# A change to a kernel

A Trainium2 kernel in Tile. Each change is traced through the code before it is run; then its result is given, and at the end why.

## The kernel

This version passes the check below. Parts that the changes do not touch are left out, as marked.

~~~python
import math
from contextlib import ExitStack
import concourse.bass as bass
import concourse.tile as tile
from concourse import mybir
from concourse.bass import ts
from concourse.masks import make_identity
from concourse._compat import with_exitstack
F32 = mybir.dt.float32
BF16 = mybir.dt.bfloat16
I32 = mybir.dt.int32
U8 = mybir.dt.uint8
AF = mybir.ActivationFunctionType
ALU = mybir.AluOpType
AX = mybir.AxisListType
PSUM = bass.MemoryType.PSUM
P = 128
FMAX = 3.4028234663852886e38
MAGIC = 12582912.0
LN_EPS = 1e-5
LAG = 30.0
RMS_EPS = 1e-8
QUANT_EPS = 1e-5
# ... lines 24 to 46 left out
):
    nc = tc.nc
    _, NL, D = x.shape
    NX = latent_ctx.shape[1]
    DH = q_gamma.shape[0]
    H = D // DH
    NPAIR = H * DH // P
    ND = D // P
    HID = w1.shape[0]
    NH = HID // P
    NQB = NL // P
    G = 256
    QPG = G // P
    NG = NL // G
    QW = 512
    NU = NL // QW
    NSUB = QW // P
# ... lines 64 to 66 left out
    out_t = out.rearrange("o (n p) d -> p (o n) d", p=P)
    NCB = (NX + P - 1) // P
    NLB = NL // P
    NKB = NCB + NLB
    NK = NKB * P
    const = ctx.enter_context(tc.tile_pool(name="const", bufs=1))
    sm = ctx.enter_context(tc.tile_pool(name="sm", bufs=4))
    ident = const.tile([P, P], F32, name="ident")
    make_identity(nc, ident)
    ones = const.tile([P, P], F32, name="ones")
    nc.gpsimd.memset(ones, 1.0)
    ones16 = const.tile([P, P], BF16, name="ones16")
    nc.vector.memset(ones16, 1.0)
    neg_half = const.tile([P, 2 * H], F32, name="neg_half")
    nc.gpsimd.memset(neg_half, -0.5)
    def inverse_root(x, floor, op, rows, shape, gpsimd=nc.gpsimd):
        gpsimd.tensor_scalar(x, x, floor, None, op)
        e = neg_half[:rows, : shape[-1]] if len(shape) == 1 else neg_half[
            :rows, : shape[0] * shape[1]
        ].rearrange("p (a b) -> p a b", a=shape[0])
        gpsimd.tensor_tensor(x, x, e, ALU.pow)
    wo_sb = const.tile([P, ND, D], F32, name="wo_sb")
    bo_sb = const.tile([P, D], F32, name="bo_sb")
    w1T = const.tile([P, ND, HID], BF16, name="w1T")
    w2T = const.tile([P, NH, D], BF16, name="w2T")
    cw_sb = const.tile([P, NH, 3], F32, name="cw_sb")
    cb_sb = const.tile([P, NH], F32, name="cb_sb")
    w_mean = const.tile([P, 2], F32, name="w_mean")
    maskc = const.tile([P, NCB], F32, name="maskc")
    OFF = 16
    xq_all = const.tile([P, ND, NL + 2 * OFF], BF16, name="xq_all")
    units1 = const.tile([P, NQB], F32, name="units1")
    for edge in (OFF - 1, OFF + NL):
        nc.gpsimd.memset(xq_all[:, :, edge : edge + 1], 0.0)
    q_un = [const.tile([P, NPAIR * QW], F32, name=f"q_un{g}") for g in range(NU)]
    qT = [t.rearrange("p (j q) -> p j q", j=NPAIR) for t in q_un]
    x1 = [q_un[qb // NSUB].rearrange("p (s d) -> p s d", d=D)[:, qb % NSUB, :] for qb in range(NQB)]
    NC = QW // 32
    sel = const.tile([P, NC], F32, name="sel")
# ... lines 106 to 108 left out
    second = const.tile([P, 1], F32, name="second")
# ... lines 110 to 112 left out
    att = ExitStack()
    keys = att.enter_context(tc.tile_pool(name="keys", bufs=1))
    kT = keys.tile([P, NPAIR, NK], F32, name="kT")
    v_sb = keys.tile([P, NKB, D], F32, name="v_sb")
# ... lines 117 to 119 left out
    mxp = att.enter_context(tc.tile_pool(name="mxp", bufs=1 if behind is None else 2))
    ps_1 = ctx.enter_context(tc.tile_pool(name="ps_1", bufs=1, space=PSUM))
    ps_b = att.enter_context(tc.tile_pool(name="ps_b", bufs=3, space=PSUM))
    ps_o = att.enter_context(tc.tile_pool(name="ps_o", bufs=1, space=PSUM))
    def big(name):
        return ps_b.tile([P, 2, 512], F32, tag="big", name=name)
    def bank(name, shape, dtype=F32):
        return ps_1.tile(shape, dtype, tag="bank", name=name)
    def halves(hh):
        return slice(hh * DH, (hh + 1) * DH)
    class InOrder:
        def __init__(self, engine):
            self.engine = engine
        def __getattr__(self, name):
            def call(*args, **kwargs):
                return tc.keep_in_program_order(getattr(self.engine, name)(*args, **kwargs))
            return call
    tensor, vector = InOrder(nc.tensor), InOrder(nc.vector)
    scalar, gpsimd = InOrder(nc.scalar), InOrder(nc.gpsimd)
    units = [(g, pr) for g in range(NU) for pr in range(NPAIR)]
    looked = [NCB] if behind is not None else [*range(NCB, NKB), *range(NCB)]
    NLK = len(looked)
    mxs = {}
    if behind is not None:
        lag = const.tile([P, len(units) * NKB], F32, name="lag")
    def raw_scores(u, j, st, start=True, tensor=tensor):
        g, pr = units[u]
        for hh in range(2):
            tensor.matmul(
                st[:, hh, :], kT[halves(hh), pr, ts(j, P)], qT[g][halves(hh), pr, :],
                start=start, stop=True,
            )
    def look(u, n, free=False):
        j = looked[n]
        if n == 0:
            mxs[u] = mxp.tile([P, 2, NC, NLK], F32, tag="mxs", name="mxs")
        st = big("sa")
        raw_scores(u, j, st, tensor=nc.tensor if free else tensor)
        if j < NCB:
            sg = mxp.tile([P, 2, QW], F32, tag="sg", name="sg")
            (nc.scalar if free else scalar).activation(
                sg, st, AF.Identity, bias=maskc[:, j : j + 1]
            )
            st = sg
        (nc.vector if free else vector).tensor_reduce(
            mxs[u][:, :, :, n], st.rearrange("p h (c i) -> p h c i", i=32), AX.X, ALU.max,
            apply_transpose=True,
        )
    shifts = {}
    def column_maxima(u, vector=vector):
        m1 = sm.tile([P, 2 * NC], F32, tag="m1", name="m1", bufs=2)
        vector.tensor_reduce(
            m1, mxs.pop(u).rearrange("p h c j -> p (h c) j"), AX.X, ALU.max
        )
        m4 = sm.tile([P, 4, 2 * NC], F32, tag="m4", name="m4", bufs=2)
        vector.tensor_copy(m4, m1.unsqueeze(1).to_broadcast([P, 4, 2 * NC]))
        return m4
    def transpose_maxima(m4, tensor=tensor):
        tp = bank("tpm", [P, 2, P])
        tensor.transpose(tp[:, 0, :], m4.rearrange("p a b -> p (a b)"), ident)
        return tp
    def row_maxima(tp, vector=vector):
        nm = sm.tile([P, 32], F32, tag="nm", name="nm", bufs=2)
        hi = sm.tile([P, 32], BF16, tag="hi", name="hi", bufs=2)
        for dst in (hi, nm):
            vector.tensor_reduce(
                dst, tp[:, 0, :].rearrange("p (a i) -> p i a", a=4), AX.X, ALU.max,
                negate=True,
            )
        return tp, nm, hi
    def place_maxima(u, tp, nm, hi, vector=vector):
        val = tp[:, 1, :32]
        vector.scalar_tensor_tensor(val, hi, second, nm, ALU.mult, ALU.add)
        rows = sm.tile([P, NC, 32], BF16, tag="rows", name="rows", bufs=2)
        vector.tensor_tensor(
            rows, val.unsqueeze(1).to_broadcast([P, NC, 32]),
            sel.unsqueeze(2).to_broadcast([P, NC, 32]), ALU.mult,
        )
        shifts[u] = rows.rearrange("p c i -> p (c i)")
    with tc.tile_pool(name="pro", bufs=1, side="right") as pro, tc.tile_pool(
        name="pw", bufs=2, side="right"
    ) as pw:
# ... lines 202 to 208 left out
        def load(i):
            latent, t0, nb, rows = groups[i]
            t = pw.tile([P, 4, D], F32, tag="tok", name="tok", bufs=8)
# ... lines 212 to 221 left out
        def column(name, src):
            t = pro.tile([P, ND], F32, name=name)
            nc.scalar.dma_start(t, src.rearrange("(c p) -> p c", p=P))
            return t
        def head_column(name, src):
            t = pro.tile([P, 1], F32, name=name)
            for i in range(P // DH):
                nc.scalar.dma_start(t[i * DH : (i + 1) * DH, :], src.rearrange("(d o) -> d o", o=1))
            return t
        lg, lb = column("lg", ln_l_g), column("lb", ln_l_b)
        wkv_sb = pro.tile([P, ND, 2 * D], F32, name="wkv_sb")
        nc.scalar.dma_start(wkv_sb, w_kv.rearrange("(c p) o -> p c o", p=P))
        wq_sb = pro.tile([P, ND, D], F32, name="wq_sb")
# ... lines 235 to 237 left out
        mask8c = pro.tile([P, NCB], U8, name="mask8c")
# ... lines 239 to 249 left out
        def normalize(i):
            latent, _, nb, rows = groups[i]
            t = toks[i]
            st = pw.tile([P, 4, 6], F32, tag="st", name="st")
            mv = pw.tile([P, 4, 2], F32, tag="mv", name="mv")
            rs = pw.tile([P, 4], F32, tag="rs", name="rs")
            for b in range(nb):
                nc.vector.bn_stats(st[:rows, b, :], t[:rows, b, :])
                nc.vector.bn_aggr(mv[:rows, b, :], st[:rows, b, :])
            r, v = rs[:rows, :nb], mv[:rows, :nb, 1]
            if latent:
                nc.vector.tensor_scalar(r, v, 1.0 + LN_EPS, None, ALU.mult)
                inverse_root(r, LN_EPS * LN_EPS, ALU.add, rows, (nb,))
            else:
                nc.vector.tensor_copy(r, v)
                inverse_root(r, LN_EPS, ALU.add, rows, (nb,))
            for b in range(nb):
                nc.vector.tensor_scalar(
                    t[:rows, b, :], t[:rows, b, :], mv[:rows, b, 0:1], rs[:rows, b : b + 1],
                    ALU.subtract, ALU.mult,
                )
        feats = {}
        def to_features(i):
            latent, _, nb, rows = groups[i]
            g, b_ = (lg, lb) if latent else (xg, xb)
            n = nb * rows
            t = toks.pop(i)
            feats[i] = pw.tile([P, ND, 512], F32, tag="feat", name="feat")
            tp = big("tp")
            for c in range(ND):
                for b in range(nb):
                    nc.tensor.transpose(
                        tp[:, c, b * rows : (b + 1) * rows], t[:rows, b, ts(c, P)],
                        ident[:rows, :rows],
                    )
                nc.scalar.activation(
                    feats[i][:, c, :n], tp[:, c, :n], AF.Identity,
                    bias=b_[:, c : c + 1], scale=g[:, c : c + 1],
                )
        later = []
        def head_norm(src, nb, rows, gamma, dst, then):
            raw = pw.tile([P, 2, D], F32, tag="raw", name="raw", bufs=4)
            sq = pw.tile([P, 2, D], F32, tag="sq", name="sq")
            ss = pw.tile([P, 2, H], F32, tag="ss", name="ss", bufs=4)
# ... lines 294 to 301 left out
            def finish():
                nn = pw.tile([P, 2, D], F32, tag="nn", name="nn")
# ... lines 304 to 308 left out
                tp = ps_o.tile([P, NPAIR, 2 * P], F32, tag="ot", name="tph")
# ... lines 310 to 318 left out
        def project_kv(j, nb, rows, feat, c0):
# ... lines 320 to 330 left out
            )
        def project_q(qb, feat, c0):
            qp = bank("qp", [P, 2, D])
            for b in range(2):
                for c in range(ND):
                    nc.tensor.matmul(
                        qp[:, b, :], feat[:, c, c0 + b * P : c0 + (b + 1) * P], wq_sb[:, c, :],
                        start=(c == 0), stop=(c == ND - 1),
                    )
            g, s = divmod(qb, NSUB)
            head_norm(qp, 2, P, qg, qT[g][:, :, s * P : (s + 2) * P], lambda: None)
# ... lines 342 to 352 left out
        def fetch_weights():
            for i, w in enumerate((w1, w2)):
                src = w.rearrange("(k a p) d -> p k a d", p=P, k=2)
                for k in range(2):
                    t = pro.tile([P, 4 * D], F32, name=f"w_sb{i}{k}")
                    nc.sync.dma_start(t.rearrange("p (a d) -> p a d", d=w.shape[1]), src[:, k])
                    w_parts[i].append(t)
        def weight_steps(i):
            part = pro.tile([P, 2], F32, name=f"part{i}")
            wr = pro.tile([P, 1], F32, name=f"wr{i}")
            wi = pro.tile([P, NH * D], BF16, name=f"wi{i}")
            wm = w_mean[:, i : i + 1]
            for k, f in enumerate(w_parts[i]):
                nc.vector.tensor_reduce(
                    part[:, k : k + 1], f, AX.X, ALU.add, apply_absolute_value=True
                )
            yield
            tot = bank("tot", [P, 1])
            for k in range(2):
                nc.tensor.matmul(tot, ones, part[:, k : k + 1], start=(k == 0), stop=(k == 1))
            nc.vector.tensor_scalar(wm, tot, 1.0 / (D * HID), QUANT_EPS, ALU.mult, ALU.max)
            nc.vector.reciprocal(wr, wm)
            yield
            for k, f in enumerate(w_parts[i]):
                nc.vector.tensor_scalar(f, f, wr, MAGIC, ALU.mult, ALU.add)
                nc.vector.tensor_scalar(f, f, MAGIC + 1.0, MAGIC - 1.0, ALU.min, ALU.max)
                nc.vector.tensor_scalar(wi[:, ts(k, 4 * D)], f, -MAGIC, None, ALU.add)
                yield
            w3 = wi.rearrange("p (a d) -> p a d", d=(w1, w2)[i].shape[1])
            for k in range(ND):
                for n in range(NH):
                    if i == 0:
                        nc.sync.dma_start(w1T[:, k, ts(n, P)], w3[:, n, ts(k, P)], transpose=True)
                    else:
                        nc.sync.dma_start(w2T[:, n, ts(k, P)], w3[:, k, ts(n, P)], transpose=True)
            yield
        def first_maxima():
            for n in range(NLK):
                look(0, n, free=True)
            mx = transpose_maxima(column_maxima(0, nc.vector), nc.tensor)
            place_maxima(0, *row_maxima(mx, nc.vector), nc.vector)
        weight_work = [step for i in range(2) for step in [weight_steps(i)] * 5]
        normalize(0)
        nc.vector.tensor_scalar(qg, qg, DH ** -0.5, None, ALU.mult)
        to_features(0)
        normalize(1)
# ... lines 399 to 418 left out
        for step in weight_work:
# ... lines 420 to 423 left out
    FRONT, MID, END, LATE = range(4)
    def at(k, call, when):
        plan.setdefault((k, when), []).append(call)
    def quant_scales(amax, n, vector=nc.vector):
        vector.tensor_scalar(amax, amax, QUANT_EPS, None, ALU.max)
        sc = sm.tile([P, QPG], F32, tag="qsc", name="qsc")
        vector.reciprocal(sc[:, :n], amax)
        vector.tensor_scalar(sc[:, :n], sc[:, :n], 127.0, None, ALU.mult)
        return sc
    def product_units(amax, i):
        vector.tensor_scalar(amax, amax, w_mean[:, i : i + 1], 1.0 / 127.0, ALU.mult, ALU.mult)
    def as_rows(cols, n):
        cm = sm.tile([P, QPG, P], F32, tag="cm", name="cm", bufs=2)
        for i in range(n):
            gpsimd.tensor_scalar(cm[:, i, :], ones, cols[:, i : i + 1], None, ALU.mult)
        return cm
    def repeat_rows(tp, cm):
        for i in range(QPG):
            tensor.transpose(tp[:, i, :], cm[:, i, :], ident)
    wk = ctx.enter_context(tc.tile_pool(name="wk", bufs=1, side="right"))
    ptp = ctx.enter_context(
        tc.tile_pool(name="ptp", bufs=4 if behind is None else 6, side="right")
    )
    acp = ctx.enter_context(tc.tile_pool(name="acp", bufs=2, side="right"))
    with att:
        def scores(u, j):
            st = big("st")
            rows = shifts[u]
            for hh in range(2):
                tensor.matmul(
                    st[:, hh, :], ones16[halves(hh), :], rows[halves(hh), :],
                    start=True, stop=False,
                )
            raw_scores(u, j, st, start=False)
            return st
        def exponential(u, j, st):
            pt = ptp.tile([P, 2, QW], F32, tag="pt", name="pt")
            i = u * NKB + j
            scalar.activation(
                pt, st, AF.Exp, bias=maskc[:, j : j + 1] if j < NCB else 0.0,
                accum_out=None if behind is None else lag[:, i : i + 1],
            )
            return pt
        def attend(u, j, pt, ot, first, last):
            g, pr = units[u]
            for hh in range(2):
                h = 2 * pr + hh
                tensor.matmul(
                    ot[halves(hh), :], v_sb[:, j, h * DH : (h + 1) * DH], pt[:, hh, :],
                    start=first, stop=last,
                )
        def add_dma(dst, src, first=False):
            if first:
                gpsimd.dma_start(dst, src)
            else:
                gpsimd.dma_start(dst, src, accum_op=ALU.add)
        def add_up(b, n, pt, sums):
            if n != 1:
                add_dma(sums[(b + n // 2) % 2], pt, b < 2)
        def add_up_vector(b, pt, sums):
            if b == 0:
                vector.tensor_copy(sums[2], pt)
            else:
                vector.tensor_tensor(sums[2], sums[2], pt, ALU.add)
        def finish_unit(k, sums, dst, end):
            box = {}
            acc, acd, acv = sums
            def denominators():
                box["dn"] = bank("dn", [P, QW])
                terms = [acv, acc, acd] if end else [acc]
                for n, term in enumerate(terms):
                    for hh in range(2):
                        tensor.matmul(
                            box["dn"][halves(hh), :], ones[:, :DH], term[:, hh, :],
                            start=(n == 0), stop=(n == len(terms) - 1),
                        )
            def divide():
                vector.reciprocal(box["dn"], box["dn"])
                vector.tensor_tensor(dst, dst, box["dn"], ALU.mult)
            if not end:
                at(k + 1, lambda: add_dma(acd, acv), FRONT)
                at(k + 3, lambda: add_dma(acc, acd), FRONT)
            at(k if end else k + 5, denominators, MID)
            at(k if end else k + 5, divide, END)
        def finish_block(k, qb, oT, sub):
            box = {}
            def project_out():
                box["po"] = bank("po", [P, D])
                for c in range(ND):
                    tensor.matmul(
                        box["po"], oT[:, c, ts(sub, P)], wo_sb[:, c, :],
                        start=(c == 0), stop=(c == ND - 1),
                    )
            def residual():
                vector.tensor_tensor(x1[qb], box["po"], x1[qb], ALU.add)
                st = sm.tile([P, 6], F32, tag="st3", name="st3")
                box["mv"] = sm.tile([P, 2], F32, tag="mv3", name="mv3")
                vector.bn_stats(st, x1[qb])
                vector.bn_aggr(box["mv"], st)
            def inverse_deviation():
                inverse_root(box["mv"][:, 1:2], LN_EPS, ALU.add, P, (1,), gpsimd)
            def normalize():
                box["y"] = wk.tile([P, D], F32, tag="y", name="y")
                vector.tensor_scalar(
                    box["y"], x1[qb], box["mv"][:, 0:1], box["mv"][:, 1:2], ALU.subtract, ALU.mult
                )
                vector.tensor_reduce(
                    units1[:, qb : qb + 1], box["y"], AX.X, ALU.max, apply_absolute_value=True
                )
                box["sc"] = quant_scales(units1[:, qb : qb + 1], 1, vector)
            def quantize():
                vector.tensor_scalar(box["y"], box["y"], box["sc"][:, 0:1], None, ALU.mult)
                box["yq"] = wk.tile([P, D], BF16, tag="yq", name="yq")
                vector.tensor_scalar(box["yq"], box["y"], MAGIC, -MAGIC, ALU.add, ALU.add)
            def transpose():
                t0 = OFF + qb * P
                for c in range(ND):
                    tc.keep_in_program_order(nc.sync.dma_start(
                        xq_all[:, c, t0 : t0 + P], box["yq"][:, ts(c, P)], transpose=True
                    ))
            def unit_row():
                product_units(units1[:, qb : qb + 1], 0)
                box["cm"] = as_rows(units1[:, qb : qb + 1], 1)
            def unit_spread():
                tb = bank("tpu", [P, P])
                tensor.transpose(tb, box["cm"][:, 0, :], ident)
                scalar.copy(ib_all[:, 1 + qb * P : 1 + (qb + 1) * P], tb)
            def bias():
                gpsimd.tensor_tensor(x1[qb], x1[qb], bo_sb, ALU.add)
            for n, call in (
                (-1, bias), (0, project_out), (0, residual), (1, inverse_deviation), (2, normalize),
                (2, quantize), (2, transpose), (2, unit_row), (3, unit_spread),
            ):
                at(k + n, call, MID if call is project_out else END)
        fp = att.enter_context(tc.tile_pool(name="fp", bufs=2))
        ib_all = fp.tile([P, NL + 2], F32, name="ib_all", bufs=1)
        for edge in (0, NL + 1):
            nc.gpsimd.memset(ib_all[:, edge : edge + 1], 0.0)
        NP = NH // 2
        NC2 = NH // 2
        groups_ = [{} for _ in range(NG)]
        chunk = {}
        def hidden(s):
            g, c = s // NP, s % NP * 2
            ph = big("ph")
# ... lines 569 to 575 left out
        def dequantize(s):
            t0 = s // NP * G
            h = fp.tile([P, 2, G + 2], F32, tag="h", name="h")
            vector.tensor_tensor(
                h, chunk[s].pop("ph")[:, :, : G + 2],
                ib_all[:, t0 : t0 + G + 2].unsqueeze(1).to_broadcast([P, 2, G + 2]), ALU.mult,
            )
            chunk[s]["h"] = h
        def first_taps(s):
            c = s % NP * 2
            h = chunk[s]["h"]
            pre = fp.tile([P, 2, G], F32, tag="pre", name="pre", bufs=3)
            side = fp.tile([P, 3, G], F32, tag="side", name="side")
            chunk[s].update(pre=pre, side=side)
            for j in range(2):
                scalar.activation(
                    pre[:, j, :], h[:, j, 1 : G + 1], AF.Identity,
                    bias=cb_sb[:, c + j : c + j + 1], scale=cw_sb[:, c + j, 1:2],
                )
            scalar.activation(side[:, 0, :], h[:, 0, 0:G], AF.Copy, scale=cw_sb[:, c, 0:1])
        def second_taps(s):
            c = s % NP * 2
            h, side = chunk[s]["h"], chunk[s]["side"]
            scalar.activation(side[:, 1, :], h[:, 1, 0:G], AF.Copy, scale=cw_sb[:, c + 1, 0:1])
            scalar.activation(side[:, 2, :], h[:, 1, 2 : G + 2], AF.Copy, scale=cw_sb[:, c + 1, 2:3])
        def last_tap(s):
            c = s % NP * 2
            h, pre, side = chunk[s]["h"], chunk[s]["pre"], chunk[s]["side"]
            gpsimd.tensor_tensor(side[:, 1, :], side[:, 1, :], side[:, 2, :], ALU.add)
            vector.scalar_tensor_tensor(
                pre[:, 0, :], h[:, 0, 2 : G + 2], cw_sb[:, c, 2:3], pre[:, 0, :], ALU.mult, ALU.add
            )
            gpsimd.tensor_tensor(pre, pre, side[:, 0:2, :], ALU.add)
        def silu(s):
            g, c = s // NP, s % NP * 2
            if c % NC2 == 0:
                t = fp.tile([P, G, NC2], F32, tag="t", name="t", bufs=4)
                groups_[g].setdefault("t", []).append(t)
            t = groups_[g]["t"][-1][:, :, c % NC2 : c % NC2 + 2]
            scalar.activation(t.rearrange("p t c -> p c t"), chunk.pop(s)["pre"], AF.Silu)
        def magnitudes(g, i):
            b = groups_[g]
            m = fp.tile([P, G], F32, tag="m", name="m")
            vector.tensor_reduce(m, b["t"][i], AX.X, ALU.max, apply_absolute_value=True)
            if i:
                vector.tensor_tensor(m, m, b["m"], ALU.max)
            b["m"] = m
        def columns(g):
            b = groups_[g]
            b["tp"] = bank("tpa", [P, QPG, P])
            for i in range(QPG):
                tensor.transpose(b["tp"][:, i, :], b["m"][:, ts(i, P)], ident)
        def scales(g):
            b = groups_[g]
            b["unit"] = sm.tile([P, QPG], F32, tag="am2", name="am2")
            vector.tensor_reduce(b["unit"], b.pop("tp"), AX.X, ALU.max)
            sc = quant_scales(b["unit"], QPG, vector)
            b["cm"] = as_rows(sc, QPG)
            product_units(b["unit"], 1)
        def rounding(g):
            b = groups_[g]
            tb = bank("tpb", [P, QPG, P])
            repeat_rows(tb, b.pop("cm"))
            for t in b["t"]:
                vector.tensor_tensor(
                    t, t, tb.rearrange("p i t -> p (i t)").unsqueeze(2).to_broadcast([P, G, NC2]),
                    ALU.mult,
                )
            b["hq"] = fp.tile([P, G, NH], BF16, tag="hq", name="hq", bufs=1)
            for i, t in enumerate(b["t"]):
                vector.tensor_scalar(b["hq"][:, :, ts(i, NC2)], t, MAGIC, -MAGIC, ALU.add, ALU.add)
        def product(g, i):
            b = groups_[g]
            if i == 0:
                b["py"] = big("py")[:, :QPG, :D]
            for c in range(NH):
                tensor.matmul(
                    b["py"][:, i, :], b["hq"][:, ts(i, P), c], w2T[:, c, :],
                    start=(c == 0), stop=(c == NH - 1),
                )
        def residual_out(g):
            b = groups_[g]
            for i in range(QPG):
                qb = g * QPG + i
                res = fp.tile([P, D], F32, tag="res", name="res")
                vector.scalar_tensor_tensor(
                    res, b["py"][:, i, :], b["unit"][:, i : i + 1], x1[qb], ALU.mult, ALU.add
                )
                nc.sync.dma_start(out_t[:, qb, :], res)
        def feed_forward(g, k, pace):
            for n in range(NP):
                s, t = g * NP + n, k + n * pace
                for m, call in (
                    (-1, hidden), (0, dequantize), (0, first_taps), (1, second_taps), (1, last_tap),
                    (3, silu),
                ):
                    at(t + m, lambda call=call, s=s: call(s), LATE)
                if n % 2:
                    at(t + 4, lambda n=n: magnitudes(g, n // 2), LATE)
            t = k + (NP - 1) * pace
            for m, call in (
                (5, columns), (5, scales), (6, rounding), (7, lambda g: product(g, 0)),
                (8, lambda g: product(g, 1)), (9, residual_out),
            ):
                at(t + m, lambda call=call: call(g), LATE)
        assert NKB == 29 and NCB == 13
        beats = [[NCB + i, i] for i in range(NCB)] + [list(range(2 * NCB, NKB))]
        NB = len(beats)
        AHEAD = NCB - 3 if NLK > 1 else 1
        pts = {}
        def unit_beat(k):
            u, b = divmod(k, NB)
            return (u, b, beats[b]) if u < len(units) else (u, b, [])
        for j in beats[0]:
            pts[0, j] = exponential(0, j, scores(0, j))
        for g, k in enumerate((43, 67, 75, 95, 103, 118, 126, 134)):
            feed_forward(g, k, 2)
        oT = mx = ot = sums = None
        for k in range(len(units) * NB):
            u, b, blocks = unit_beat(k)
# ... lines 696 to 698 left out
            if b == 0:
                if pr == 0:
                    oT = wk.tile([P, NPAIR, QW], F32, tag="oT", name="oT", bufs=2)
                ot = ps_o.tile([P, QW], F32, tag="ot", name="ot")
                sums = [
                    acp.tile([P, 2, QW], F32, tag=t, name=t) for t in ("acc", "acd", "acv")
                ]
            for call in plan.pop((k, FRONT), []):
                call()
            for n, j in enumerate(blocks):
                add_up(b, n, pts[u, j], sums)
            for j in following:
                pts[v, j] = exponential(v, j, scores(v, j))
            if ahead:
                for n in range(NLK):
# ... lines 714 to 719 left out
            for n, j in enumerate(blocks):
                attend(u, j, pts[u, j], ot, (b, n) == (0, 0), (b, n) == (NB - 1, 2))
            if b == NB - 1:
                vector.tensor_copy(oT[:, pr, :], ot)
            for call in plan.pop((k, END), []):
                call()
            add_up_vector(b, pts[u, blocks[1]], sums)
            for j in blocks:
                del pts[u, j]
            if ahead and b == AHEAD + 1:
                place_maxima(u + 1, *row_maxima(transpose_maxima(mx)))
            if b == NB - 1:
                finish_unit(k + 1, sums, oT[:, pr, :], not ahead)
                if pr == NPAIR - 1:
                    nc.sync.dma_start(
                        q_un[g].rearrange("p (s d) -> p s d", d=D), x_t[:, ts(g, NSUB), :]
                    )
                    for sub in range(NSUB):
                        finish_block(
                            k + 8 + 2 * sub if ahead else k + 2 + sub, g * NSUB + sub, oT, sub
                        )
            for call in plan.pop((k, LATE), []):
                call()
        while plan:
# ... lines 744 to 747 left out
    if behind is not None:
        worst = sm.tile([P, 1], F32, tag="worst", name="worst")
        nc.vector.tensor_reduce(worst, lag, AX.X, ALU.max)
        nc.vector.tensor_scalar(worst, worst, math.exp(LAG), None, ALU.is_gt)
        many = bank("many", [P, 1])
        nc.tensor.matmul(many, ones, worst, start=True, stop=True)
        nc.vector.tensor_copy(behind, many)
@with_exitstack
def kernel_body(ctx: ExitStack, tc: tile.TileContext, *args: bass.AP):
    flags = ctx.enter_context(tc.tile_pool(name="flags", bufs=1))
    behind = flags.tile([P, 1], I32, name="behind")
    layer(tc, *args, behind)
    count = tc.nc.values_load(behind[0:1, 0:1], min_val=0, max_val=P)
    with tc.If(count > 0):
        layer(tc, *args, None)
_INS = [
# ... lines 764 to 768 left out
_OUTS = [((1, 2048, 256), 'float32')]
def kernel(**inputs):
# ... lines 771 to 777 left out
    for name in _INS:
        a = _np.ascontiguousarray(inputs[name])
        arrays[f"in_{name}_dram"] = a
        args.append(nc.dram_tensor(f"in_{name}_dram", a.shape, _mybir.dt.from_np(a.dtype), kind="ExternalInput").ap())
    for i, (shape, dtype) in enumerate(_OUTS):
        dt = _mybir.dt.from_np(_np.dtype(dtype))
        args.append(nc.dram_tensor(f"out_{i}_dram", shape, dt, kind="ExternalOutput").ap())
# ... lines 785 to 790 left out
~~~

## The check

Each version is built for the chip and then run in the instruction-level simulator with its race detector on. The run must end, and the outputs must be finite and agree with the reference within bounds. A version can fail by a data race, a semaphore race, a deadlock, NaN or inf, wrong values, a read of memory that it has not written, or a refusal by the build. The simulator fills memory that was never written with NaN and refuses most reads of bytes that still belong to an earlier tile. Tile gives a tile its slot at its first write; tiles of one tag take their slots in the order in which the code first writes them, while other ready work may be reordered; a deadlock over slots is found when the kernel is built. The race detector takes semaphore waits and drains, with what follows from them, as order. Queue order serves between TensorE's matmuls and transposes, except in the row-tile case below; on another engine it does not order a compute instruction's write after an earlier compute instruction's read, whatever the distance. It also counts as data races, when nothing orders them, two engines on one PSUM bank and 32-partition quadrant, reads included; two matmuls from different row tiles of one tiling mode into one bank and quadrant; and two Pool instructions in which different Q7 cores both read or both write the same 16 partitions, the cores being counted from each operand's start partition. A wait on an engine's compute instruction covers its earlier compute instructions. Most reads of SBUF or PSUM bytes last written under another tensor's name are refused, padding included.

## Change 1, to the kernel above

~~~diff
--- before.py
+++ after.py
@@ -73,6 +73,8 @@
     sm = ctx.enter_context(tc.tile_pool(name="sm", bufs=4))
     ident = const.tile([P, P], F32, name="ident")
     make_identity(nc, ident)
+    ident16 = const.tile([P, P], BF16, name="ident16")
+    nc.vector.tensor_copy(ident16, ident)
     ones = const.tile([P, P], F32, name="ones")
     nc.gpsimd.memset(ones, 1.0)
     ones16 = const.tile([P, P], BF16, name="ones16")
@@ -141,7 +143,7 @@
     NLK = len(looked)
     mxs = {}
     if behind is not None:
-        lag = const.tile([P, len(units) * NKB], F32, name="lag")
+        near = const.tile([P, len(units)], F32, name="near")
     def raw_scores(u, j, st, start=True, tensor=tensor):
         g, pr = units[u]
         for hh in range(2):
@@ -151,10 +153,16 @@
             )
     def look(u, n, free=False):
         j = looked[n]
+        st = big("sa")
+        raw_scores(u, j, st, tensor=nc.tensor if free else tensor)
+        if behind is not None:
+            mxs[u] = mxp.tile([P, 1], F32, tag="mxs", name="mxs")
+            (nc.vector if free else vector).tensor_reduce(
+                mxs[u], st.rearrange("p h q -> p (h q)"), AX.X, ALU.max
+            )
+            return
         if n == 0:
             mxs[u] = mxp.tile([P, 2, NC, NLK], F32, tag="mxs", name="mxs")
-        st = big("sa")
-        raw_scores(u, j, st, tensor=nc.tensor if free else tensor)
         if j < NCB:
             sg = mxp.tile([P, 2, QW], F32, tag="sg", name="sg")
             (nc.scalar if free else scalar).activation(
@@ -167,6 +175,10 @@
         )
     shifts = {}
     def column_maxima(u, vector=vector):
+        if behind is not None:
+            m = sm.tile([P, P], F32, tag="m4", name="m4", bufs=2)
+            vector.tensor_copy(m, mxs.pop(u).to_broadcast([P, P]))
+            return m
         m1 = sm.tile([P, 2 * NC], F32, tag="m1", name="m1", bufs=2)
         vector.tensor_reduce(
             m1, mxs.pop(u).rearrange("p h c j -> p (h c) j"), AX.X, ALU.max
@@ -176,9 +188,15 @@
         return m4
     def transpose_maxima(m4, tensor=tensor):
         tp = bank("tpm", [P, 2, P])
-        tensor.transpose(tp[:, 0, :], m4.rearrange("p a b -> p (a b)"), ident)
+        tensor.transpose(
+            tp[:, 0, :], m4 if behind is not None else m4.rearrange("p a b -> p (a b)"), ident
+        )
         return tp
     def row_maxima(tp, vector=vector):
+        if behind is not None:
+            nm = sm.tile([P, 1], F32, tag="nm", name="nm", bufs=2)
+            vector.tensor_reduce(nm, tp[:, 0, :], AX.X, ALU.max, negate=True)
+            return tp, nm, None
         nm = sm.tile([P, 32], F32, tag="nm", name="nm", bufs=2)
         hi = sm.tile([P, 32], BF16, tag="hi", name="hi", bufs=2)
         for dst in (hi, nm):
@@ -188,6 +206,12 @@
             )
         return tp, nm, hi
     def place_maxima(u, tp, nm, hi, vector=vector):
+        if behind is not None:
+            bias = sm.tile([P, NCB + 1], F32, tag="bias", name="bias", bufs=2)
+            vector.tensor_scalar(bias[:, :NCB], maskc, nm, None, ALU.add)
+            vector.tensor_copy(bias[:, NCB:], nm)
+            shifts[u] = bias
+            return
         val = tp[:, 1, :32]
         vector.scalar_tensor_tensor(val, hi, second, nm, ALU.mult, ALU.add)
         rows = sm.tile([P, NC, 32], BF16, tag="rows", name="rows", bufs=2)
@@ -442,12 +466,15 @@
             tensor.transpose(tp[:, i, :], cm[:, i, :], ident)
     wk = ctx.enter_context(tc.tile_pool(name="wk", bufs=1, side="right"))
     ptp = ctx.enter_context(
-        tc.tile_pool(name="ptp", bufs=4 if behind is None else 6, side="right")
+        tc.tile_pool(name="ptp", bufs=5 if behind is None else 6, side="right")
     )
     acp = ctx.enter_context(tc.tile_pool(name="acp", bufs=2, side="right"))
     with att:
         def scores(u, j):
             st = big("st")
+            if behind is not None:
+                raw_scores(u, j, st)
+                return st
             rows = shifts[u]
             for hh in range(2):
                 tensor.matmul(
@@ -458,11 +485,12 @@
             return st
         def exponential(u, j, st):
             pt = ptp.tile([P, 2, QW], F32, tag="pt", name="pt")
-            i = u * NKB + j
-            scalar.activation(
-                pt, st, AF.Exp, bias=maskc[:, j : j + 1] if j < NCB else 0.0,
-                accum_out=None if behind is None else lag[:, i : i + 1],
-            )
+            if behind is not None:
+                i = min(j, NCB)
+                bias = shifts[u][:, i : i + 1]
+            else:
+                bias = maskc[:, j : j + 1] if j < NCB else 0.0
+            scalar.activation(pt, st, AF.Exp, bias=bias)
             return pt
         def attend(u, j, pt, ot, first, last):
             g, pr = units[u]
@@ -472,40 +500,51 @@
                     ot[halves(hh), :], v_sb[:, j, h * DH : (h + 1) * DH], pt[:, hh, :],
                     start=first, stop=last,
                 )
-        def add_dma(dst, src, first=False):
+        def add_dma(dst, src, first):
             if first:
                 gpsimd.dma_start(dst, src)
             else:
                 gpsimd.dma_start(dst, src, accum_op=ALU.add)
-        def add_up(b, n, pt, sums):
-            if n != 1:
-                add_dma(sums[(b + n // 2) % 2], pt, b < 2)
-        def add_up_vector(b, pt, sums):
-            if b == 0:
-                vector.tensor_copy(sums[2], pt)
+        def add_up(u, b, n, pt, sums):
+            acc, acd, acv = sums
+            if (n == 0 or (n == 1 and b % 2)) and (u < len(units) - 1 or b < NB - 3):
+                i = 3 * (b // 2) + b % 2 + n
+                add_dma(sums[i % 2], pt, i < 2)
+            elif b == 0 and n == 1:
+                vector.tensor_copy(acv, pt)
             else:
-                vector.tensor_tensor(sums[2], sums[2], pt, ALU.add)
-        def finish_unit(k, sums, dst, end):
+                vector.tensor_tensor(acv, acv, pt, ALU.add)
+        def finish_unit(k, u, sums, dst):
             box = {}
             acc, acd, acv = sums
+            end = u == len(units) - 1
+            def join(part):
+                vector.tensor_tensor(acv, acv, part, ALU.add)
             def denominators():
                 box["dn"] = bank("dn", [P, QW])
-                terms = [acv, acc, acd] if end else [acc]
-                for n, term in enumerate(terms):
-                    for hh in range(2):
-                        tensor.matmul(
-                            box["dn"][halves(hh), :], ones[:, :DH], term[:, hh, :],
-                            start=(n == 0), stop=(n == len(terms) - 1),
-                        )
+                for hh in range(2):
+                    tensor.matmul(
+                        box["dn"][halves(hh), :], ones[:, :DH], acv[:, hh, :],
+                        start=True, stop=True,
+                    )
             def divide():
-                vector.reciprocal(box["dn"], box["dn"])
-                vector.tensor_tensor(dst, dst, box["dn"], ALU.mult)
-            if not end:
-                at(k + 1, lambda: add_dma(acd, acv), FRONT)
-                at(k + 3, lambda: add_dma(acc, acd), FRONT)
-            at(k if end else k + 5, denominators, MID)
-            at(k if end else k + 5, divide, END)
-        def finish_block(k, qb, oT, sub):
+                r = box["r"] = wk.tile([P, QW], F32, tag="r", name="r")
+                vector.reciprocal(r, box["dn"])
+                vector.tensor_tensor(dst, dst, r, ALU.mult)
+            def compare():
+                within = wk.tile([P, QW], BF16, tag="within", name="within")
+                vector.tensor_scalar(within, box["r"], math.exp(LAG), None, ALU.is_le)
+                vector.scalar_tensor_tensor(
+                    within, box["r"], math.exp(-LAG), within, ALU.is_ge, ALU.mult
+                )
+                vector.tensor_reduce(near[:, u : u + 1], within, AX.X, ALU.min)
+            at(k - 2 if end else k + 1, lambda: join(acc), FRONT)
+            at(k - 1 if end else k + 2, lambda: join(acd), FRONT)
+            at(k if end else k + 2, denominators, MID)
+            at(k if end else k + 2, divide, END)
+            if behind is not None:
+                at(k + 5 if end else k + 3, compare, END)
+        def finish_block(k, qb, oT, sub, last):
             box = {}
             def project_out():
                 box["po"] = bank("po", [P, D])
@@ -533,14 +572,22 @@
                 box["sc"] = quant_scales(units1[:, qb : qb + 1], 1, vector)
             def quantize():
                 vector.tensor_scalar(box["y"], box["y"], box["sc"][:, 0:1], None, ALU.mult)
-                box["yq"] = wk.tile([P, D], BF16, tag="yq", name="yq")
+                box["yq"] = wk.tile([P, D], BF16, tag="yq", name="yq", bufs=2)
                 vector.tensor_scalar(box["yq"], box["y"], MAGIC, -MAGIC, ALU.add, ALU.add)
             def transpose():
                 t0 = OFF + qb * P
+                if last:
+                    tp = bank("tpy", [P, ND, P], BF16)
+                    for c in range(ND):
+                        tensor.transpose(tp[:, c, :], box["yq"][:, ts(c, P)], ident16)
+                    scalar.copy(xq_all[:, :, t0 : t0 + P], tp)
+                    return
                 for c in range(ND):
                     tc.keep_in_program_order(nc.sync.dma_start(
                         xq_all[:, c, t0 : t0 + P], box["yq"][:, ts(c, P)], transpose=True
                     ))
+            def bias():
+                gpsimd.tensor_tensor(x1[qb], x1[qb], bo_sb, ALU.add)
             def unit_row():
                 product_units(units1[:, qb : qb + 1], 0)
                 box["cm"] = as_rows(units1[:, qb : qb + 1], 1)
@@ -548,11 +595,9 @@
                 tb = bank("tpu", [P, P])
                 tensor.transpose(tb, box["cm"][:, 0, :], ident)
                 scalar.copy(ib_all[:, 1 + qb * P : 1 + (qb + 1) * P], tb)
-            def bias():
-                gpsimd.tensor_tensor(x1[qb], x1[qb], bo_sb, ALU.add)
             for n, call in (
                 (-1, bias), (0, project_out), (0, residual), (1, inverse_deviation), (2, normalize),
-                (2, quantize), (2, transpose), (2, unit_row), (3, unit_spread),
+                (2, quantize), (2, unit_row), (2, transpose), (3, unit_spread),
             ):
                 at(k + n, call, MID if call is project_out else END)
         fp = att.enter_context(tc.tile_pool(name="fp", bufs=2))
@@ -581,23 +626,22 @@
                 ib_all[:, t0 : t0 + G + 2].unsqueeze(1).to_broadcast([P, 2, G + 2]), ALU.mult,
             )
             chunk[s]["h"] = h
-        def first_taps(s):
+        def taps(s):
             c = s % NP * 2
             h = chunk[s]["h"]
             pre = fp.tile([P, 2, G], F32, tag="pre", name="pre", bufs=3)
             side = fp.tile([P, 3, G], F32, tag="side", name="side")
             chunk[s].update(pre=pre, side=side)
+            for n, j, tap in ((1, 1, 0), (2, 1, 2), (0, 0, 0)):
+                scalar.activation(
+                    side[:, n, :], h[:, j, tap : G + tap], AF.Copy,
+                    scale=cw_sb[:, c + j, tap : tap + 1],
+                )
             for j in range(2):
-                scalar.activation(
-                    pre[:, j, :], h[:, j, 1 : G + 1], AF.Identity,
-                    bias=cb_sb[:, c + j : c + j + 1], scale=cw_sb[:, c + j, 1:2],
-                )
-            scalar.activation(side[:, 0, :], h[:, 0, 0:G], AF.Copy, scale=cw_sb[:, c, 0:1])
-        def second_taps(s):
-            c = s % NP * 2
-            h, side = chunk[s]["h"], chunk[s]["side"]
-            scalar.activation(side[:, 1, :], h[:, 1, 0:G], AF.Copy, scale=cw_sb[:, c + 1, 0:1])
-            scalar.activation(side[:, 2, :], h[:, 1, 2 : G + 2], AF.Copy, scale=cw_sb[:, c + 1, 2:3])
+                vector.tensor_scalar(
+                    pre[:, j, :], h[:, j, 1 : G + 1], cw_sb[:, c + j, 1:2], cb_sb[:, c + j : c + j + 1],
+                    ALU.mult, ALU.add,
+                )
         def last_tap(s):
             c = s % NP * 2
             h, pre, side = chunk[s]["h"], chunk[s]["pre"], chunk[s]["side"]
@@ -609,7 +653,7 @@
         def silu(s):
             g, c = s // NP, s % NP * 2
             if c % NC2 == 0:
-                t = fp.tile([P, G, NC2], F32, tag="t", name="t", bufs=4)
+                t = fp.tile([P, G, NC2], F32, tag="t", name="t", bufs=3)
                 groups_[g].setdefault("t", []).append(t)
             t = groups_[g]["t"][-1][:, :, c % NC2 : c % NC2 + 2]
             scalar.activation(t.rearrange("p t c -> p c t"), chunk.pop(s)["pre"], AF.Silu)
@@ -632,64 +676,61 @@
             sc = quant_scales(b["unit"], QPG, vector)
             b["cm"] = as_rows(sc, QPG)
             product_units(b["unit"], 1)
-        def rounding(g):
+        def scales_spread(g):
+            tb = bank("tpb", [P, QPG, P])
+            repeat_rows(tb, groups_[g].pop("cm"))
+            groups_[g]["tb"] = fp.tile([P, G], F32, tag="tb", name="tb")
+            scalar.copy(groups_[g]["tb"], tb.rearrange("p i t -> p (i t)"))
+        def rounding(g, i):
             b = groups_[g]
-            tb = bank("tpb", [P, QPG, P])
-            repeat_rows(tb, b.pop("cm"))
-            for t in b["t"]:
-                vector.tensor_tensor(
-                    t, t, tb.rearrange("p i t -> p (i t)").unsqueeze(2).to_broadcast([P, G, NC2]),
-                    ALU.mult,
-                )
-            b["hq"] = fp.tile([P, G, NH], BF16, tag="hq", name="hq", bufs=1)
-            for i, t in enumerate(b["t"]):
-                vector.tensor_scalar(b["hq"][:, :, ts(i, NC2)], t, MAGIC, -MAGIC, ALU.add, ALU.add)
+            t = b["t"][i]
+            vector.tensor_tensor(
+                t, t, b["tb"].unsqueeze(2).to_broadcast([P, G, NC2]), ALU.mult
+            )
+            if i == 0:
+                b["hq"] = fp.tile([P, G, NH], BF16, tag="hq", name="hq", bufs=1)
+            vector.tensor_scalar(b["hq"][:, :, ts(i, NC2)], t, MAGIC, -MAGIC, ALU.add, ALU.add)
         def product(g, i):
             b = groups_[g]
-            if i == 0:
-                b["py"] = big("py")[:, :QPG, :D]
+            py = big("py")[:, 0, :D]
             for c in range(NH):
                 tensor.matmul(
-                    b["py"][:, i, :], b["hq"][:, ts(i, P), c], w2T[:, c, :],
-                    start=(c == 0), stop=(c == NH - 1),
-                )
-        def residual_out(g):
-            b = groups_[g]
-            for i in range(QPG):
-                qb = g * QPG + i
-                res = fp.tile([P, D], F32, tag="res", name="res")
-                vector.scalar_tensor_tensor(
-                    res, b["py"][:, i, :], b["unit"][:, i : i + 1], x1[qb], ALU.mult, ALU.add
-                )
-                nc.sync.dma_start(out_t[:, qb, :], res)
+                    py, b["hq"][:, ts(i, P), c], w2T[:, c, :], start=(c == 0), stop=(c == NH - 1)
+                )
+            qb = g * QPG + i
+            res = fp.tile([P, D], F32, tag="res", name="res")
+            vector.scalar_tensor_tensor(
+                res, py, b["unit"][:, i : i + 1], x1[qb], ALU.mult, ALU.add
+            )
+            nc.sync.dma_start(out_t[:, qb, :], res)
         def feed_forward(g, k, pace):
             for n in range(NP):
                 s, t = g * NP + n, k + n * pace
                 for m, call in (
-                    (-1, hidden), (0, dequantize), (0, first_taps), (1, second_taps), (1, last_tap),
-                    (3, silu),
+                    (-1, hidden), (-1, dequantize), (0, taps), (1, last_tap), (1 + pace, silu),
                 ):
                     at(t + m, lambda call=call, s=s: call(s), LATE)
                 if n % 2:
-                    at(t + 4, lambda n=n: magnitudes(g, n // 2), LATE)
-            t = k + (NP - 1) * pace
+                    at(t + 2 + pace, lambda n=n: magnitudes(g, n // 2), LATE)
+            t = k + (NP - 1) * pace + pace
             for m, call in (
-                (5, columns), (5, scales), (6, rounding), (7, lambda g: product(g, 0)),
-                (8, lambda g: product(g, 1)), (9, residual_out),
+                (3, columns), (3, scales), (4, scales_spread), (4, lambda g: rounding(g, 0)),
+                (5, lambda g: rounding(g, 1)), (6, lambda g: product(g, 0)),
+                (6, lambda g: product(g, 1)),
             ):
                 at(t + m, lambda call=call: call(g), LATE)
-        assert NKB == 29 and NCB == 13
-        beats = [[NCB + i, i] for i in range(NCB)] + [list(range(2 * NCB, NKB))]
+        blocks_ = [*range(NCB, NCB + 4), *range(NCB), *range(NCB + 4, NKB)]
+        beats = [blocks_[i : i + 3] for i in range(0, NKB, 3)]
         NB = len(beats)
-        AHEAD = NCB - 3 if NLK > 1 else 1
+        AHEAD = NB - 4 if NLK > 1 else 1
         pts = {}
         def unit_beat(k):
             u, b = divmod(k, NB)
             return (u, b, beats[b]) if u < len(units) else (u, b, [])
         for j in beats[0]:
             pts[0, j] = exponential(0, j, scores(0, j))
-        for g, k in enumerate((43, 67, 75, 95, 103, 118, 126, 134)):
-            feed_forward(g, k, 2)
+        for g, k in enumerate((29, 47, 55, 67, 75, 86, 90, 94)):
+            feed_forward(g, k, 2 if g < 5 else 1)
         oT = mx = ot = sums = None
         for k in range(len(units) * NB):
             u, b, blocks = unit_beat(k)
@@ -701,12 +742,14 @@
                     oT = wk.tile([P, NPAIR, QW], F32, tag="oT", name="oT", bufs=2)
                 ot = ps_o.tile([P, QW], F32, tag="ot", name="ot")
                 sums = [
-                    acp.tile([P, 2, QW], F32, tag=t, name=t) for t in ("acc", "acd", "acv")
+                    acp.tile([P, 2, QW], F32, tag=t[:2], name=t, bufs=b_)
+                    for t, b_ in (("acc", 3), ("acd", 3), ("vec", 2))
                 ]
+                finish_unit(k + NB, u, sums, oT[:, pr, :])
             for call in plan.pop((k, FRONT), []):
                 call()
             for n, j in enumerate(blocks):
-                add_up(b, n, pts[u, j], sums)
+                add_up(u, b, n, pts[u, j], sums)
             for j in following:
                 pts[v, j] = exponential(v, j, scores(v, j))
             if ahead:
@@ -718,25 +761,21 @@
             for call in plan.pop((k, MID), []):
                 call()
             for n, j in enumerate(blocks):
-                attend(u, j, pts[u, j], ot, (b, n) == (0, 0), (b, n) == (NB - 1, 2))
+                attend(u, j, pts.pop((u, j)), ot, (b, n) == (0, 0), (b, n) == (NB - 1, len(blocks) - 1))
             if b == NB - 1:
                 vector.tensor_copy(oT[:, pr, :], ot)
             for call in plan.pop((k, END), []):
                 call()
-            add_up_vector(b, pts[u, blocks[1]], sums)
-            for j in blocks:
-                del pts[u, j]
             if ahead and b == AHEAD + 1:
                 place_maxima(u + 1, *row_maxima(transpose_maxima(mx)))
             if b == NB - 1:
-                finish_unit(k + 1, sums, oT[:, pr, :], not ahead)
                 if pr == NPAIR - 1:
                     nc.sync.dma_start(
                         q_un[g].rearrange("p (s d) -> p s d", d=D), x_t[:, ts(g, NSUB), :]
                     )
                     for sub in range(NSUB):
                         finish_block(
-                            k + 8 + 2 * sub if ahead else k + 2 + sub, g * NSUB + sub, oT, sub
+                            k + (5 if ahead else 2) + sub, g * NSUB + sub, oT, sub, not ahead
                         )
             for call in plan.pop((k, LATE), []):
                 call()
@@ -747,8 +786,8 @@
                     call()
     if behind is not None:
         worst = sm.tile([P, 1], F32, tag="worst", name="worst")
-        nc.vector.tensor_reduce(worst, lag, AX.X, ALU.max)
-        nc.vector.tensor_scalar(worst, worst, math.exp(LAG), None, ALU.is_gt)
+        nc.vector.tensor_reduce(worst, near, AX.X, ALU.min)
+        nc.vector.tensor_scalar(worst, worst, 0.5, None, ALU.is_lt)
         many = bank("many", [P, 1])
         nc.tensor.matmul(many, ones, worst, start=True, stop=True)
         nc.vector.tensor_copy(behind, many)
~~~

### Trace

1. The diff, hunk by hunk.
- `ident16`: BF16 copy of `ident`, in `const`.
- `lag` becomes `near` [P, units].
- `look`, `column_maxima`, `transpose_maxima`, `row_maxima`, `place_maxima`: with `behind` set, one maximum per unit, ending in a `bias` tile [P, NCB+1]. With `behind` None the old path stays.
- `ptp`: 4 to 5 buffers for None, 6 for the first layer.
- `scores`, `exponential`: the shift becomes the Exp bias in the first layer.
- `add_up`, `finish_unit`: new split between DMA and VectorE, joins on VectorE, `r`, and `compare`. Tags are "ac" (3) and "ve" (2).
- `finish_block`: `yq` gets 2 buffers, and the last group transposes on TensorE in bank `tpy`.
- `taps`, `silu` (`t` 4 to 3), `scales_spread`, `rounding`, `product`, the `feed_forward` schedule.
- `beats` in threes, `AHEAD = NB - 4`, the main loop, the final test.

2. New beats. NKB = 29 and NCB = 13, so `blocks_` has 4 + 13 + 12 = 29 entries. `range(0, 29, 3)` gives NB = 10: nine beats of 3 and a last of 2. `attend` uses `len(blocks) - 1` for the stop flag, so it falls on (9, 1). That is consistent.

3. Are the partial sums each initialised? For b=0, n=0, i = 0 goes to acc as a plain DMA. For b=1, n=0, i = 1 goes to acd as a plain DMA; n=1, i = 2 accumulates on acc. b=3 gives 4 and 5; b=9 gives 13 and 14. `acv` is copied at b=0, n=1, before the add at n=2. In the last unit beats 7 to 9 go to VectorE, and joins come at k-2 (b=8) and k-1 (b=9), after the last DMA at b=6. All blocks are counted once.

4. Can "ac" with 3 slots stall for good? Unit u holds acc and acd. The next acc takes the third slot at b=0. The next acd is first written at b=1, after `join(acc)` in FRONT of that same beat. That join needs only earlier DMAs. The acc after it comes a unit later, long after `join(acd)`. "ve" is released by the denominators at b=2. No cycle.

5. First-layer shift. `mxs[u]` [P,1] is spread to [P,P] and transposed, so every row holds all 128 key maxima; the reduce with negate gives one nm. `bias` has both parts written: `[:, :NCB]` and `[:, NCB:]`. Index `min(j, NCB)` stays inside 14 columns. With 2 buffers, bias(u+2) is written at b=2 of unit u+1, after the last exponential of u at b=8 of u. A common shift per unit cancels in the quotient, and `compare` covers range.

6. The bank tag with one buffer. At the end, project_out of sub 3 (MID) is followed in END by `unit_spread` of sub 0 and `tpy` of sub 1, before residual of sub 3 in the text. Does TensorE block VectorE? Residual needs only po, and the VectorE work before it (normalize, quantize, product_units of sub 1) needs nothing from the blocked transposes. yq of sub 2 reuses that of sub 0, whose transpose ran a beat earlier. It closes. The PSUM transpose output is BF16 like its input, as the Trainium skill's PSUM page has it: transposes write the input dtype, and 128-element unit-step runs are aligned pairs.

7. pt slots in the first layer. In a beat, `exponential` for `following` is issued before `attend` of the current blocks. Live tiles are 3 + 3 = 6, and the pool has 6. Fits.

8. pt slots with `behind` None, bufs=5. The same 3 + 3 = 6 are wanted. The third following Exp must wait for a current pt, which is released only after its `attend` on TensorE. The question is what TensorE must pass first. `scores` three times: the `big` tag has 3 slots, and the first two are freed by Exps 1 and 2; the third st stays held by the waiting Exp. Next, with `ahead`, come the looks of the next unit, before the attends.

9. A look in this layer at a context block (`j < NCB`) writes `sa` in `big`, and the reader that frees it is `scalar.activation(sg, st, ...)` through `InOrder`, thus after the blocked third Exp. The Trainium skill's TensorE page calls the ScalarE queue strict FIFO. Look one takes one free `big` slot and look two the other. Look three needs a slot, which needs sg of look one, which needs Exp three, which needs the first `attend`, which stands after look three in the program order held for `tensor`. That is a cycle.

10. Does a beat hold three looks with context blocks in front? NLK = 16 + 13 = 29, latent blocks first, and AHEAD = 10 - 4 = 6. The distribution condition is in the left-out lines. All 29 must precede `column_maxima`, whose result is consumed at b = 7. Spread evenly over six or so beats this is four or five a beat, so middle beats hold three or more looks starting with context blocks. Only a lopsided spread, all latents in the first beat and two context looks per beat, would escape.

11. Did the earlier version have this shape? Its beats were 2 + 2 = 4 pts in 4 slots while looks ran (b below about 10). Only the beat of b=11 wanted 2 + 3 = 5, with no looks then. The third st could sit in `big` while TensorE went on to `attend`. So the old count was resolved, and 5 slots against 6 tiles beside looks is new.

12. Do other releases help? DMA reads of pt in `add_up` and VectorE adds come earlier and finish, but the `attend` read is still needed for each pt. mxp's `sg` with one buffer only adds a constraint. The None layer is built whatever the data, being inside `tc.If`.

13. The rest, briefly. `t` with 3 buffers: a group has two `t` tiles. The group at 86 wants its first near 91, the next group (90) near 92 to 96, while rounding for 86 falls at 86 + 7 + 1 + 4 = 98 and 99. Group 86 takes 2 tiles, and group 90's first silu is at 92, its second tile at 90 + 4 + 2 = 96. The fourth tile at 96 needs group 86's first `t`, freed by rounding(0) at 98. ScalarE silu would block while `scales_spread` at 98 is a ScalarE copy behind it. This depends on NP = NH/2, and HID is not printed: with NP = 4, (NP-1)*1 + 1 = 4, giving rounding at 94 and 95, before 96. It closes for NP = 4.

14. Weighing. The accumulation, the shift and the bank order hold. In the fallback layer six pt tiles meet five slots while context looks fill `big`, and the in-order ScalarE and TensorE streams close a ring. The build would be expected to find it when it assigns slots. The one unseen line is how looks are spread over beats. Forecast: a deadlock over slots.

Verdict before the run: it deadlocks (chance of passing: 24 in 100).

### Result

The version deadlocked.

~~~text
DeadlockException: Deadlock detected!
Tile pt_5881 (needed by I-5882, InstActivation from kernel.py::137) is waiting for a slot of tag 'pt' (without tag= or offset=, a tile's tag is its name) of pool 'ptp' (bufs=5); all of that tag's slots are held by pt_5817, pt_5824, pt_5831, pt_5867, pt_5874.
Tile sa_5899 (needed by I-5900, InstMatmult from kernel.py::137) is waiting for a slot of tag 'big' of pool 'ps_b' (bufs=3); all of that tag's slots are held by sa_5887, sa_5893, st_5876.
If the tiles on a line above must be live at the same time, raise bufs= for their tag or give some of them another tag.
  line 824, in kernel: with _tile.TileContext(nc) as tc:
~~~

## Trying a fix

Steps 8 to 10 name it: pt_5881 is the sixth pt for five slots, and sa_5899 lacks a `big` slot behind sa_5887, sa_5893 and st_5876. A sixth buffer is needed. Separately, `dequantize` at beat 28 reads column 257 of `ib_all`, which `unit_spread` writes at 29.

~~~diff
--- before.py
+++ after.py
@@ -467,5 +467,5 @@
     wk = ctx.enter_context(tc.tile_pool(name="wk", bufs=1, side="right"))
     ptp = ctx.enter_context(
-        tc.tile_pool(name="ptp", bufs=5 if behind is None else 6, side="right")
+        tc.tile_pool(name="ptp", bufs=6, side="right")
     )
     acp = ctx.enter_context(tc.tile_pool(name="acp", bufs=2, side="right"))
@@ -708,5 +708,5 @@
                 s, t = g * NP + n, k + n * pace
                 for m, call in (
-                    (-1, hidden), (-1, dequantize), (0, taps), (1, last_tap), (1 + pace, silu),
+                    (-1, hidden), (0, dequantize), (0, taps), (1, last_tap), (1 + pace, silu),
                 ):
                     at(t + m, lambda call=call, s=s: call(s), LATE)
~~~

Six slots hold three current and three following tiles, so every Exp runs before the looks. The fallback grows by 4 KiB per partition, yet its printed tiles total less than the first layer's did before the change, so space should suffice. With `dequantize` at offset 0, `unit_spread` comes first in beats 29, 47 and 67; `ph` holds one `big` slot for a beat, leaving two that keep turning over. Left-out lines and the `near` test remain risks. Chance of passing: 72 in 100.

The patched version was refused by the build.

~~~text
ValueError: Not enough space for pool "fp" with 46.09375 kb per partition, max_allocated=0 in MemoryType.SB. There was 43.03125 kb per partition left
  Pool allocated at kernel.py:603
  line 825, in kernel: kernel_body(tc, *args)
~~~

### A second try, on top of the first

The slot cure stands, but its patch fell short on space: the build stops before slots are assigned anew. Pool `fp` asks 46.09375 kb and 43.03125 are left, 3.0625 too few. The sixth `pt` added 2 x 512 x 4 bytes, 4 kb; with five, 47.03125 would have been left. The layer is likely the fallback, since only there is `ptp` larger than in change 1. Its `mxp` holds `mxs`, 3712 bytes, and `sg`, 2 x 512 x 4 bytes or 4 kb; the first layer never writes `sg`. A repair has to free 3.0625 kb. `sg` is only a copy between the masking activation and the `tensor_reduce`. ScalarE may write fp32 to PSUM, so the activation can write `st` in place and free the whole 4 kb.

~~~diff
--- before.py
+++ after.py
@@ -165,9 +165,7 @@
             mxs[u] = mxp.tile([P, 2, NC, NLK], F32, tag="mxs", name="mxs")
         if j < NCB:
-            sg = mxp.tile([P, 2, QW], F32, tag="sg", name="sg")
             (nc.scalar if free else scalar).activation(
-                sg, st, AF.Identity, bias=maskc[:, j : j + 1]
-            )
-            st = sg
+                st, st, AF.Identity, bias=maskc[:, j : j + 1]
+            )
         (nc.vector if free else vector).tensor_reduce(
             mxs[u][:, :, :, n], st.rearrange("p h (c i) -> p h c i", i=32), AX.X, ALU.max,
~~~

Without `sg` the pool has 47.03125 kb against 46.09375, so 0.9375 is spare. The activation reads and writes the same elements, and `tensor_reduce` already reads `st` from PSUM for latent blocks. A context look now keeps its `big` slot until VectorE has reduced it, which waits for no later TensorE work, so six `pt` slots still break the ring. Risks are left-out lines, another slot cycle in the fallback, and values or `near`. Chance of passing: 73 in 100.

The patched version passed the check.

The pass confirms that six `pt` slots end the ring and that masking in place fits; the version was not run on a chip. The patch cures the deadlock. It gives up the earlier `dequantize`; emitting `unit_spread` at 2 could have kept it. No run tested that hunk alone. The first forecast's "total less than the first layer's did" is false: its `looked` was `[NCB]`, so `sg` was never written there.

## Why change 1 failed

A `pt` slot is freed only when its readers are done, and TensorE and ScalarE keep code order here, since the calls go through `InOrder`; the code and the message give this rule. Before the change, the fallback's beats that ran looks wanted four `pt` tiles and had four.

The build's second refusal rests on another rule: the pools open together must fit one partition.

The column of `ib_all` is a third point, read from the code: a tile's bytes have to be written earlier in program order than VectorE reads them. `h` spans G + 2 columns, so its last one belongs to the next block. With `dequantize` at 0, `unit_spread` came first, in END of the same beat; the change's -1 put the read one beat before it. No run showed this alone.

On a chip. The build stops while the instructions are being ordered, so no program exists and nothing reaches a chip.

The trace in hindsight. The verdict was right. Steps 8 and 9 decided it. Step 11 is false in "Only the beat of b=11 wanted 2 + 3 = 5": beats 0 to 12 were pairs and 13 the triple, so b=12 and b=13 wanted five.

Step 13 is false in "rounding for 86 falls at 86 + 7 + 1 + 4 = 98 and 99" and "second tile at 90 + 4 + 2 = 96". `wi` of NH*D filled by two parts of 4*D gives NH=8 and NP=4, so `scales_spread` is at 94, not 98, rounding is at 94 and 95, and the second tile is at 94. It still closes, because group 86's calls are queued first. Also false there is "The group at 86 wants its first near 91": its first `silu` is at 86 + 1 + 1 = 88.

Step 6 is false in "whose transpose ran a beat earlier": sub 0 transposes at k + 4 and sub 2 writes its `yq` at k + 6, two beats later. The conclusion stands.

Step 10 guessed the spread of looks over beats from left-out lines; the result settles that at least three met in one beat. The trace did not compare the moved `dequantize` with `unit_spread`, nor ask whether a sixth `pt` would fit; the patched version mends the first and makes room for the second.

To carry over. When a change enlarges the batch of tiles produced ahead of the consumer, count old plus new live tiles against `bufs` in every variant of the pool. Where they exceed it, follow the in-order engines to see whether other work, such as looks on a shared PSUM tag, stands before the releasing read. Before raising `bufs`, add up the space of that variant.
